# A change to a kernel

A Trainium2 kernel in raw Bass. Each change is traced through the code before it is run; then its result is given, and at the end why.

## The inputs

From the reference program:

~~~python
kernel_name = 'mk_seq_postln_d2_jaxref_r8_8b5587'
~~~

The reference program's inputs, by name, type and shape:

~~~text
L0_attn_x: float32 [16, 256, 128]
L0_attn_Wq: float32 [128, 128]
L0_attn_Wk: float32 [128, 128]
L0_attn_Wv: float32 [128, 128]
L0_attn_Eq: float32 [129, 8]
L0_attn_Ek: float32 [129, 8]
L0_attn_Ev: float32 [129, 8]
L0_ffn_Wqkv: float32 [6, 128, 3072]
L0_ffn_q_scale: float32 [6, 64]
L0_ffn_k_scale: float32 [6, 64]
L0_ffn_Wo: float32 [6, 1024, 128]
L0_ffn_ln_g: float32 [6, 128]
L0_ffn_ln_b: float32 [6, 128]
L0_ffn_W1: float32 [6, 128, 682]
L0_ffn_b1: float32 [6, 682]
L0_ffn_W2: float32 [6, 341, 128]
L0_ffn_b2: float32 [6, 128]
L1_attn_Wqkv: float32 [128, 384]
L1_attn_bqkv: float32 [384]
L1_attn_Wout: float32 [128, 128]
L1_attn_bout: float32 [128]
L1_ffn_gate_w: float32 [128, 8]
L1_ffn_w1: float32 [8, 128, 64]
L1_ffn_b1: float32 [8, 64]
L1_ffn_w2: float32 [8, 64, 128]
L1_ffn_b2: float32 [8, 128]
~~~

## The kernel

This version passes the check below. Parts that the changes do not touch are left out, as marked.

~~~python
from contextlib import ExitStack
import numpy as np
import concourse.bass as bass
from concourse import mybir
F32 = mybir.dt.float32
BF16 = mybir.dt.bfloat16
F32R = mybir.dt.float32r
ALU = mybir.AluOpType
ACT = mybir.ActivationFunctionType
AX = mybir.AxisListType
P = 128
B, S, D = 16, 256, 128
LT = S // P
NT = B * LT
H, HD = 16, 8
SCALE_A = 1.0 / HD ** 0.5
# ... lines 17 to 19 left out
LB = P // HD
NLB = P // LB
NG, GC = 4, P // 4
TABW = NREX - LB + 1
DEPTH, BH, BD, WIN = 6, 16, 64, 32
# ... lines 25 to 43 left out
    part, channel = p[:, None, None] // GC, p[:, None, None] % GC
# ... lines 45 to 51 left out
    half = np.arange(0, BD, 2, dtype=f)
# ... lines 53 to 78 left out
    at, count = {}, {}
    bank_of = {name: k % banks for k, name in enumerate(orders["loop"])}
    for part, order in orders.items():
        at[part], count[part] = {}, [0] * banks
# ... lines 83 to 87 left out
    first, loop = count["first"], count["loop"]
# ... lines 89 to 93 left out
def build_program(nc, T, out, stop=99):
    ctx = ExitStack()
    with ctx:
        def sb(stack, name, shape, dt=F32):
            return stack.enter_context(nc.sbuf_tensor(name, shape, dt))
        def sem(name):
            return ctx.enter_context(nc.semaphore(name))
# ... lines 101 to 106 left out
        gmask = sb(ctx, "gmask", [P, LB])
        ones = sb(ctx, "ones", [P, P])
        neghalf = sb(ctx, "neghalf", [P, LB])
        pause = sb(ctx, "pause", [P, 1])
        xcur = sb(ctx, "xcur", [P, LT, D])
        xT = sb(ctx, "xT", [P, S])
        psum = ctx.enter_context(nc.psum_tensor("psum", [P, 8, 512], F32))
        bank = [psum[:, i, :] for i in range(8)]
# ... lines 115 to 119 left out
        with ExitStack() as st:
# ... lines 121 to 251 left out
            x_copied, ring_full, ring_free = sem("a_x_copied"), [sem("a_ring_full0"), sem("a_ring_full1")], \
# ... lines 253 to 255 left out
            turn_full, turn_out, diag_ok, high_ok, queries_ok, values_ok = (
# ... lines 257 to 260 left out
            with nc.Block() as block:
# ... lines 262 to 279 left out
                def _(pe):
                    def sequence(part, b):
                        def room(name):
                            r, number = ring_fill(part, b, name)
                            pe.wait_ge(ring_free[r], number)
                            return ring[r], ring_full[r]
                        def out_of(name):
                            r, number = ring_fill(part, b, name)
                            pe.wait_ge(ring_free[r], number + 1)
                        def turn_x():
                            pe.wait_ge(x_copied, 1 if part == "first" else b + 2)
                            r, full = room("x")
                            for t in range(LT):
                                last = nc.tensor.transpose(r[:, t * P:(t + 1) * P], xcur[:, t, :], ident[:, :])
                            last.then_inc(full, 1)
                        def project_groups(names, rep):
                            for name in names:
                                r, full = room(name)
                                for j in range(2):
                                    last = nc.tensor.matmul(r[:, j * S:(j + 1) * S],
                                                            rep[:, 2 * name[1] + j, :, :].rearrange("p a c -> p (a c)"),
                                                            xT[:, :], start=(j == 0), stop=(j == 1), skip_group_check=True)
                                last.then_inc(full, 1)
                        def project_v():
                            r, full = room("v")
                            for t in range(LT):
                                last = nc.tensor.matmul(r[:, t * D:(t + 1) * D], xT[:, t * P:(t + 1) * P], wv[:, :],
                                                        start=(t == 0), stop=(t == 1), skip_group_check=True)
                            last.then_inc(full, 1)
                        def spread_block(name):
                            if name is None:
                                return
                            sums, parts, of = (sum_q, q_next, qs) if name[0] == "qb" else (sum_k, k_parts, ks)
# ... lines 313 to 330 left out
                        def scores(s, blocks=()):
                            lt, hq = s // 4, s % 4
# ... lines 333 to 339 left out
                            for mt in range(LT):
                                o = score[s % 2][:, mt, :].rearrange("p (h m) -> p h m", h=4)
                                hs = slice(hq * 4, hq * 4 + 4)
                                nc.tensor.matmul(o, q_parts[:, hq, lt * P:(lt + 1) * P], k_diag[:, hs, mt * P:(mt + 1) * P],
                                                 start=True, stop=False, skip_group_check=True)
                                for n in range(NLB):
                                    blk = mt * NLB + n
                                    v = lt * P - blk * LB + S - LB
                                    nc.tensor.matmul(o[:, :, n * LB:(n + 1) * LB], eq_tab[:, v:v + P],
                                                     k_blk[:, hs, blk * LB:(blk + 1) * LB], start=False, stop=False,
                                                     skip_group_check=True)
# ... lines 351 to 370 left out
                        def outputs(g):
                            pe.wait_ge(turn_out, b * 8 + 2 * g + 2)
                            lt, hh = g // 2, g % 2
                            if g == 0:
                                pe.wait_ge(values_ok, b + 1)
                            for n, name in enumerate(y(g)):
                                r, full = room(name)
                                for j in range(2):
                                    blk = lt * NLB + 2 * n + j
                                    for mt in range(LT):
                                        w = probsT[:, mt, 2 * n + j, :, :].rearrange("p h l -> p (h l)")
                                        c = hh * (1 + VW)
                                        last = nc.tensor.matmul(r[:, j * YW:(j + 1) * YW], w, values[:, mt, blk, c:c + YW],
                                                                start=(j == 0 and mt == 0), stop=(j == 1 and mt == 1),
                                                                skip_group_check=True)
# ... lines 386 to 395 left out
                        ahead = part == "loop"
# ... lines 397 to 435 left out
                def _(act):
                    def sequence(part, b):
                        def take(name):
                            r, number = ring_fill(part, b, name)
                            act.wait_ge(ring_full[r], number)
                            return ring[r], ring_free[r]
                        def turned_x():
                            r, free = take("x")
                            nc.scalar.copy(xT[:, :], r[:, 0:S]).then_inc(free, 1)
                        def high_parts(names, parts):
                            for name in names:
                                r, _ = take(name)
                                nc.scalar.copy(parts[:, 2 * name[1]:2 * name[1] + 2, :],
                                               r.rearrange("p (g s) -> p g s", g=2)).then_inc(high_ok, 1)
                        def next_queries():
                            for name in qs:
                                r, number = ring_fill(part, b, name)
                                act.wait_ge(ring_free[r], number + 1)
                            nc.scalar.copy(q_parts[:, :, :], q_next[:, :, :].bitcast(F32)).then_inc(queries_ok, 1)
                        def projected_v():
                            r, free = take("v")
                            nc.scalar.copy(v_next[:, :, :].rearrange("p t c -> p (t c)"), r[:, 0:LT * D]).then_inc(free, 1)
# ... lines 458 to 469 left out
                        def exps(s):
                            act.wait_ge(bias_ok, b * 8 + s + 1)
                            for h in range(4):
                                last = nc.scalar.activation(
                                    probs[:, s % 2, h, :].rearrange("p (t m) -> p t m", t=LT),
                                    score[s % 2][:, :, h * P:(h + 1) * P], ACT.Exp,
                                    bias=nbias[:, s % 2, h:h + 1], scale=SCALE_A)
                            last.then_inc(exp_done, 1)
# ... lines 478 to 483 left out
                        if part == "first":
                            turned_x()
                            high_parts(qs, q_next)
                            high_parts(ks, k_parts)
                            projected_v()
                            next_queries()
                            next_values()
                            return
                        ahead = part == "loop"
                        exps(0)
                        if ahead:
                            turned_x()
                        for s in range(1, 8):
                            exps(s)
                            if s == 3 and ahead:
                                projected_v()
                            if s < 7:
                                turns(s - 1)
                            if s == 1 and ahead:
# ... lines 503 to 513 stand in the diff
                        sequence("loop", b)
                    sequence("last", B - 1)
                @block.vector
                def _(dve):
                    for f in ring_free:
                        dve.sem_inc(f, 1)
                    def sequence(part, b):
                        def take(name):
                            r, number = ring_fill(part, b, name)
                            dve.wait_ge(ring_full[r], number)
                            return ring[r], ring_free[r]
                        def maxima(s):
# ... lines 526 to 530 left out
                            nc.vector.tensor_scalar(nbias[:, s % 2, :], nmax[:, s % 2, :], -SCALE_A, None,
                                                    ALU.mult).then_inc(bias_ok, 1)
                        def low_parts(names, parts, rows):
                            for name in names:
                                r, free = take(name)
                                dve.wait_ge(high_ok, (0 if part == "first" else b * 4 + 4)
                                            + (qs + ks).index(name) + 1)
                                gs = slice(2 * name[1], 2 * name[1] + 2)
                                for at in rows:
                                    last = nc.vector.tensor_tensor(parts[at, gs, :],
                                                                   r[at].rearrange("p (g s) -> p g s", g=2),
                                                                   parts[at, gs, :].bitcast(F32), ALU.subtract)
                                last.then_inc(free, 1)
                        def blocks(names, blk):
                            for name in names:
                                r, free = take(name)
                                nc.vector.tensor_tensor(
                                    blk[:, 2 * name[1]:2 * name[1] + 2, :].rearrange("p h (n l) -> p (h n) l", l=LB),
                                    r.rearrange("p (n l) -> p n l", l=LB),
                                    gmask[:, None, :].broadcast_to((P, 2 * S // LB, LB)), ALU.mult).then_inc(free, 1)
                        def relative_keys(lt):
                            for name in rk(lt):
# ... lines 553 to 555 left out
                                nc.vector.tensor_tensor(
# ... lines 557 to 559 left out
                                    ALU.add).then_inc(free, 1)
                        def outputs(g):
                            for n, name in enumerate(y(g)):
# ... lines 563 to 565 left out
                                nc.vector.tensor_tensor(ymask[:, 2 * n:2 * n + 2, :], r[:, :, 1 - hh:YW - hh],
                                                        own[:, None, hh * VW:hh * VW + 24 * HD]
                                                        .broadcast_to((P, 2, 24 * HD)), ALU.mult).then_inc(ymask_ok, 1)
# ... lines 569 to 571 left out
                            nc.vector.tensor_reduce(ysum[:, :, :], ymask[:, :, :].rearrange("p n (g d) -> p n d g", d=HD),
                                                    AX.X, ALU.add).then_inc(ysum_ok, 1)
                            dve.wait_ge(ysum_ok, b * 4 + g + 1)
                            nc.vector.tensor_tensor(yout[:, bass.ds(b * 4 + g, 1), :].rearrange("p a (n d) -> p (a n) d", d=HD),
                                                    ysum[:, :, :], rsum[:, g % 2, :, None].broadcast_to((P, 8, HD)),
                                                    ALU.mult).then_inc(yout_ok, 1)
# ... lines 578 to 584 left out
                        ahead = part == "loop"
# ... lines 586 to 620 left out
                def _(sp):
                    with sp.Fori(0, B) as b:
                        for g in range(4):
                            lt, hh = g // 2, g % 2
# ... lines 625 to 703 left out
        with ExitStack() as st:
# ... lines 705 to 722 left out
            rot, qk = sb(st, "b_rot", [P, 2, 16, BD]), sb(st, "b_qk", [P, 2, 16, BD])
# ... lines 724 to 744 left out
            x_copied, x_full, hi_done, lo_done = sem("b_x_copied"), sem("b_x_full"), sem("b_hi_done"), sem("b_lo_done")
# ... lines 746 to 821 left out
            with nc.Block() as block:
# ... lines 823 to 879 left out
                        def room(part, b, name):
                            i, number = ring_fill(part, l, b, name)
                            pe.wait_ge(ring_free[i], number)
                            return ring[i], ring_full[i]
                        def out_of(part, b, name):
                            i, number = ring_fill(part, l, b, name)
                            pe.wait_ge(ring_free[i], number + 1)
                        def turn_x(seq):
                            pe.wait_ge(x_copied, 16 * (seq + 1))
                            for t in range(LT):
                                last = nc.tensor.transpose(bank[0][:, t * P:(t + 1) * P], xcur[:, t, :], ident[:, :])
                            last.then_inc(x_full, 1)
# ... lines 892 to 1091 left out
                def _(act):
                    with act.Fori(0, DEPTH) as l:
# ... lines 1094 to 1098 left out
                        def take(part, b, name):
                            i, number = ring_fill(part, l, b, name)
                            act.wait_ge(ring_full[i], number)
                            return ring[i], ring_free[i]
# ... lines 1103 to 1137 left out
                        def exps(s, m):
                            act.wait_ge(sub_done, m)
                            if s % 2:
                                nc.scalar.activation(pp[:, :, P - WIN:P], pp0[:, :, :], ACT.Exp)
                            nc.scalar.activation(pr[:, s % 2, :, :], pr[:, s % 2, :, :], ACT.Exp).then_inc(exp_done, 1)
# ... lines 1143 to 1165 left out
                        def gates(i, q):
                            for k, c in ((0, 0), (0, 1), (2, 2)):
# ... lines 1168 to 1170 left out
                                last = nc.scalar.activation(gel[0:w, q, c, :], r, ACT.Gelu,
                                                            bias=b1[0:w, 3 + c:4 + c])
# ... lines 1173 to 1190 left out
                def _(dve):
# ... lines 1192 to 1196 left out
                    with dve.Fori(0, DEPTH) as l:
# ... lines 1198 to 1203 left out
                        def take(part, b, name):
                            i, number = ring_fill(part, l, b, name)
                            dve.wait_ge(ring_full[i], number)
                            return ring[i], ring_free[i]
# ... lines 1208 to 1256 left out
                        def residual(part, b, s, m):
                            r, free = take(part, b, ("w", s))
                            xt = X[:, bass.ds(b * 2 * LT + s // SEQ * LT + s % 2, 1), :].rearrange("p a c -> p (a c)")
                            nc.vector.tensor_tensor(xt, r[:, 0:D], xt, ALU.add).then_inc(x_attn, 1)
                            dve.wait_ge(x_attn, m + 1)
                            dve.sem_inc(free, 1)
                        def normalise(part, b, s, m):
                            for half in range(2):
                                r, free = take(part, b, (f"o{half}", s))
                                r4 = r[:, 0:4 * (BD + 1)].rearrange("p (h d) -> p h d", h=4)
                                hs = slice(4 * half, 4 * half + 4)
                                nc.vector.reciprocal(rs[:, hs], r4[:, :, BD]).then_inc(rs_done, 1)
                                dve.wait_ge(rs_done, 2 * (m - 1) + half + 1)
                                nc.vector.tensor_tensor(o[:, hs, :], r4[:, :, 0:BD],
                                                        rs[:, hs, None].broadcast_to((P, 4, BD)),
                                                        ALU.mult).then_inc(o_done, 1)
                                dve.wait_ge(o_done, 2 * (m - 1) + half + 1)
                                dve.sem_inc(free, 1)
# ... lines 1275 to 1295 left out
                        def norm_x(part, i, pair, q):
# ... lines 1297 to 1307 left out
                            nc.vector.tensor_scalar(fvar[:, q, :], mv[:, q, :, 1], EPS, None,
                                                    ALU.add).then_inc(var_done, 1)
                        def scale_x(part, i, pair, q):
# ... lines 1311 to 1313 left out
                            for t in range(LT):
                                nc.vector.tensor_scalar(xn[:, q, t, :], xs[:, t, :], mv[:, q, t, 0:1],
                                                        frstd[:, q, t:t + 1], ALU.subtract,
                                                        ALU.mult).then_inc(xn_done, 1)
                            dve.wait_ge(xn_done, n * 4 + 2 * q + 2)
                            dve.sem_inc(fr_free[q], 1)
# ... lines 1320 to 1331 left out
                        def pair_residual(part, i, q):
                            dve.wait_ge(fr_full[q], pair_fill(part, l, i, "out"))
                            xt = X[:, bass.ds(i * 2 * LT + q * LT, LT), :]
                            nc.vector.tensor_tensor(xt, fring[q][:, 0:S].rearrange("p (t c) -> p t c", t=LT), xt,
                                                    ALU.add).then_inc(x_ffn, 1)
                            dve.wait_ge(x_ffn, B + (l * NP + i) * 2 + q + 1)
                            dve.sem_inc(fr_free[q], 1)
                        def pair_slot(part, i):
                            ahead = {"first": 0, "loop": i + 1, "last": None}[part]
                            if part != "last":
                                for q in range(2):
                                    norm_x(part, i, ahead, q)
                                for q in range(2):
                                    scale_x(part, i, ahead, q)
# ... lines 1346 to 1350 left out
                        dve.wait_ge(wf_ld, (l + 1) * 16 * N_WF)
                        pair_slot("first", 0)
                        with dve.Fori(0, NP - 1) as i:
                            pair_slot("loop", i)
                        pair_slot("last", NP - 1)
        layer_norm("ln2", residual=XR)
        if stop == 2:
# ... lines 1358 to 1372 stand in the diff
            nmax = sb(st, "c_nmax", [P, 2, 4])
            rsum = sb(st, "c_rsum", [P, H])
            o = sb(st, "c_o", [P, H, HD])
            oT = sb(st, "c_oT", [P, P])
            ld = sem("c_ld")
            with nc.Block() as block:
                @block.sync
                def _(sp):
# ... lines 1381 to 1395 stand in the diff
                @block.vector
# ... lines 1397 to 1404 stand in the diff
            CSLOTS = {"first": range(-4, 0), "loop": range(NSC), "last": range(NSC)}
# ... lines 1406 to 1420 stand in the diff
                        fills.append(("w", j // 4))
                return fills
# ... lines 1423 to 1430 stand in the diff
            with nc.Block() as block:
                @block.gpsimd
                def _(pool):
                    with pool.Fori(0, B // 2) as b:
# ... lines 1435 to 1445 stand in the diff
                    def slots(part, b):
                        def room(name):
                            _, number = misc_fill(part, b, name)
                            pe.wait_ge(misc_free, number)
                            return misc
                        def out_of(name):
                            _, number = misc_fill(part, b, name)
                            pe.wait_ge(misc_free, number + 1)
                        def turn_x(q, seq):
                            pe.wait_ge(x_copied, seq + 1)
                            r = room(("x", q))
# ... lines 1457 to 1469 stand in the diff
                                last = nc.tensor.matmul(r[:, t * D:(t + 1) * D], xT[:, t * P:(t + 1) * P],
                                                        wqkv_c[:, 2 * D:3 * D], start=(t == 0), stop=(t == 1),
                                                        skip_group_check=True)
                            last.then_inc(misc_full, 1)
                        def scores(s, m):
                            q, lt, hq = s // CS, s % CS // 4, s % 4
                            if cvalid(part, s - 2):
                                pe.wait_ge(exp_done, m - 2)
# ... lines 1478 to 1488 stand in the diff
                                    mask = mask_in if mt == lt else mask_all
                                    last = nc.tensor.matmul(sc.rearrange("p (h m) -> p h m", h=4), ident80[:, :],
                                                            mask[:, None, :].broadcast_to((P, 4, P)),
                                                            start=False, stop=True, skip_group_check=True)
                            last.then_inc(score_full, 1)
                        def turn(s, m):
                            pe.wait_ge(exp_done, m)
                            if cvalid(part, s - 1):
# ... lines 1497 to 1502 left out
                        def outputs(s, m):
                            q, hq, tile = s // CS, s % 4, s // 4
                            pe.wait_ge(turn_out, m)
                            if hq == 0 and not (part == "first"):
                                pe.wait_ge(o_ok, b * 4 + tile)
                            for h in range(4):
                                hh = hq * 4 + h
                                for mt in range(LT):
                                    last = nc.tensor.matmul(o_bank[:, hh * (HD + 1):(hh + 1) * (HD + 1)],
                                                            probsT[:, s % 2, mt, h, :], vones[:, q % 2, mt, hh, :],
                                                            start=(hh == 0 and mt == 0), stop=(hh == H - 1 and mt == 1),
                                                            skip_group_check=True)
                            if hq == 3:
                                last.then_inc(o_full, 1)
                        def turn_outputs(tile):
                            pe.wait_ge(o_ok, b * 4 + tile + 1)
                            r = room(("oT", tile))
                            nc.tensor.transpose(r[:, 0:P], o[:, :, :].rearrange("p h d -> p (h d)"),
                                                ident[:, :]).then_inc(misc_full, 1)
                        def project_out(tile):
                            out_of(("oT", tile))
                            r = room(("w", tile))
                            nc.tensor.matmul(r[:, 0:D], oT[:, :], wout[:, :], start=True, stop=False)
                            nc.tensor.matmul(r[:, 0:D], ones[0:1, :], bias_o[:, :], start=False,
# ... lines 1527 to 1533 stand in the diff
                                scores(j + 4, m + 4)
                            if cvalid(part, j + 3):
                                turn(j + 3, m + 3)
# ... lines 1537 to 1547 stand in the diff
                                turn_outputs((j + 1) // 4)
                            if j % 4 == 3 and cvalid(part, j):
                                project_out(j // 4)
                    slots("first", 0)
                    with pe.Fori(0, B // 2 - 1) as b:
                        slots("loop", b)
                    slots("last", B // 2 - 1)
                @block.scalar
                def _(act):
                    def slots(part, b):
                        def take(name):
                            _, number = misc_fill(part, b, name)
                            act.wait_ge(misc_full, number)
# ... lines 1561 to 1572 stand in the diff
                                last = nc.scalar.activation(
                                    probs[:, s % 2, h, :].rearrange("p (t m) -> p t m", t=LT),
                                    score[s % 2][:, :, h * P:(h + 1) * P], ACT.Exp, bias=nmax[:, s % 2, h:h + 1])
                            last.then_inc(exp_done, 1)
                        def turns(s, m):
                            act.wait_ge(turn_full, m)
                            for mt in range(LT):
                                last = nc.scalar.copy(probsT[:, s % 2, mt, :, :],
                                                      turned[mt].rearrange("p (h l) -> p h l", h=4))
# ... lines 1582 to 1600 stand in the diff
                    slots("last", B // 2 - 1)
                @block.vector
                def _(dve):
                    dve.sem_inc(misc_free, 1)
                    def slots(part, b):
                        def take(name):
                            _, number = misc_fill(part, b, name)
                            dve.wait_ge(misc_full, number)
                        def maxima(s, m):
                            dve.wait_ge(score_full, m)
# ... lines 1611 to 1616 stand in the diff
                                                    misc[:, 0:LT * D].rearrange("p (t h d) -> p t h d", t=LT, h=H),
                                                    bias_v[:, :].rearrange("p (h d) -> p h d", h=H)[:, None, :, :]
                                                    .broadcast_to((P, LT, H, HD)), ALU.add).then_inc(misc_free, 1)
                        def normalise(tile):
                            n = b * 4 + tile + 1
                            dve.wait_ge(o_full, n)
                            r3 = o_bank[:, 0:H * (HD + 1)].rearrange("p (h d) -> p h d", h=H)
                            nc.vector.reciprocal(rsum[:, :], r3[:, :, 0]).then_inc(rsum_ok, 1)
                            dve.wait_ge(rsum_ok, n)
                            nc.vector.tensor_tensor(o[:, :, :], r3[:, :, 1:HD + 1],
                                                    rsum[:, :, None].broadcast_to((P, H, HD)),
                                                    ALU.mult).then_inc(o_ok, 1)
                        def turned_outputs(tile):
                            take(("oT", tile))
                            nc.vector.tensor_copy(oT[:, :], misc[:, 0:P]).then_inc(misc_free, 1)
                        def residual(tile):
# ... lines 1633 to 1646 stand in the diff
                                turned_outputs((j + 1) // 4)
                            if j % 4 == 3 and cvalid(part, j):
                                residual(j // 4)
                    slots("first", 0)
                    with dve.Fori(0, B // 2 - 1) as b:
                        slots("loop", b)
                    slots("last", B // 2 - 1)
# ... lines 1654 to 1656 left out
        with ExitStack() as st:
# ... lines 1658 to 1660 left out
            w2 = sb(st, "d_w2", [P, NPR, D])
            b2 = sb(st, "d_b2", [NEXP, D])
# ... lines 1663 to 1673 left out
            ld = sem("d_ld")
            x_copied, xT_full, xT_ok, lg_full, ct_full, ct_ok = (
                sem(f"d_{n}") for n in ("x_copied", "xT_full", "xT_ok", "lg_full", "ct_full", "ct_ok"))
# ... lines 1677 to 1679 left out
            with nc.Block() as block:
                @block.sync
                def _(sp):
                    sp.dma_start(gate_w[:, :], T["L1_ffn_gate_w"]).then_inc(ld, 16)
                    sp.dma_start(lower[:, :, :].rearrange("p a c -> p (a c)"), T["lower"]).then_inc(ld, 16)
                    sp.dma_start(w1[:, :, :], T["L1_ffn_w1"].rearrange("e d h -> d e h")).then_inc(ld, 16)
                    sp.dma_start(b1[:, :], T["L1_ffn_b1"].rearrange("(a e) h -> (e h) a", e=2),
                                 allow_slow_non_contiguous=True).then_inc(ld, 16)
                    sp.dma_start(w2[:, :, :], T["L1_ffn_w2"].rearrange("(a e) h d -> (e h) a d", e=2)).then_inc(ld, 16)
                    sp.dma_start(b2[:, :], T["L1_ffn_b2"]).then_inc(ld, 16)
                    sp.dma_start(rows[:, :, :].rearrange("p a c -> p (a c)"), T["expert_rows"]).then_inc(ld, 16)
                    sp.wait_ge(ld, 16 * 7)
            xT_b, lg_b, ct_b = bank[0], bank[1], bank[2]
            with nc.Block() as block:
                @block.gpsimd
                def _(pool):
                    with pool.Fori(0, B) as b:
                        nc.gpsimd.tensor_copy(xcur[:, :, :], X[:, bass.ds(b * LT, LT), :]).then_inc(x_copied, 1)
                        pool.wait_ge(xT_full, b + 1)
                @block.tensor
                def _(pe):
                    with pe.Fori(0, B) as b:
                        pe.wait_ge(x_copied, b + 1)
# ... lines 1703 to 1715 left out
                def _(act):
                    with act.Fori(0, B) as b:
                        act.wait_ge(xT_full, b + 1)
                        nc.scalar.copy(xT[:, :], xT_b[:, 0:S])
                        nc.scalar.copy(xT_all[:, bass.ds(b * S, S)], xT_b[:, 0:S]).then_inc(xT_ok, 1)
                        for t in range(LT):
                            act.wait_ge(max_ok, b * LT + t + 1)
                            nc.scalar.activation(gexp[:, :], lg_b[:, t * NEXP:(t + 1) * NEXP], ACT.Exp,
                                                 bias=gmax[:, 0:1], accum_out=gsum[:, 0:1]).then_inc(exp_ok, 1)
                        act.wait_ge(ct_full, b + 1)
                        nc.scalar.copy(coefT_all[:, bass.ds(b * S, S)], ct_b[0:NEXP, 0:S]).then_inc(ct_ok, 1)
                @block.vector
                def _(dve):
                    with dve.Fori(0, B) as b:
                        dve.wait_ge(lg_full, b + 1)
                        for t in range(LT):
# ... lines 1732 to 1737 left out
                            nc.vector.tensor_scalar(gate[:, :], gexp[:, :], grec[:, 0:1], None, ALU.mult).then_inc(gate_ok, 1)
# ... lines 1739 to 1744 left out
                            nc.vector.tensor_tensor(equal[:, :, :], equal[:, :, :], lower[:, :, :], ALU.mult).then_inc(cmp_ok, 1)
# ... lines 1746 to 1760 left out
            with nc.Block() as block:
# ... lines 1762 to 1767 left out
                def _(pe):
                    with pe.Fori(0, B) as b:
                        for a in range(NPR):
                            last = nc.tensor.matmul(h_b[:, a // 2, (a % 2) * S:(a % 2) * S + S],
                                                    w1[:, 2 * a:2 * a + 2, :].rearrange("p e h -> p (e h)"),
                                                    xT_all[:, bass.ds(b * S, S)], start=(a % 2 == 0), stop=(a % 2 == 1),
                                                    skip_group_check=True)
                        last.then_inc(h_full, 1)
                        pe.wait_ge(c_copied, b + 1)
                        for a in range(NPR):
                            last = nc.tensor.matmul(cb_b[:, a // 2, (a % 2) * S:(a % 2) * S + S], rows[:, a, :],
                                                    coefT[:, :], start=(a % 2 == 0), stop=(a % 2 == 1),
                                                    skip_group_check=True)
# ... lines 1781 to 1834 left out
~~~

## The check

Each version is built for the chip and then run in the instruction-level simulator with its race detector on. The run must end, and the outputs must be finite and agree with the reference within bounds. A version can fail by a data race, a semaphore race, a deadlock, NaN or inf, wrong values, a read of memory that it has not written, or a refusal by the build. The simulator fills memory that was never written with NaN and refuses most reads of bytes that still belong to an earlier tile.

## Change 1, to the kernel above

~~~diff
--- before.py
+++ after.py
@@ -503,11 +503,10 @@
                                 high_parts(qs, q_next)
                             if s == 2 and ahead:
                                 high_parts(ks, k_parts)
-                        if ahead:
-                            next_queries()
                         turns(6)
                         turns(7)
                         if ahead:
+                            next_queries()
                             next_values()
                     sequence("first", 0)
                     with act.Fori(0, B - 1) as b:
@@ -1358,15 +1357,16 @@
             return store_stream("stop")
         with ExitStack() as st:
             wqkv_c = sb(st, "c_wqkv", [P, 3 * D])
-            bias_q, bias_k = sb(st, "c_bias_q", [P, 1]), sb(st, "c_bias_k", [P, 1])
+            wq_rep, wk_rep = (sb(st, n, [P, NG, 4, GC]) for n in ("c_wq_rep", "c_wk_rep"))
+            bias_q, bias_k = sb(st, "c_bias_q", [P, NG]), sb(st, "c_bias_k", [P, NG])
+            head_rows = sb(st, "c_head_rows", [P, 4])
             bias_v, bias_o = sb(st, "c_bias_v", [P, D]), sb(st, "c_bias_o", [1, D])
             wout = sb(st, "c_wout", [P, D])
-            kmask = sb(st, "c_kmask", [P, H])
             mask0 = sb(st, "c_mask0", [P, P])
             mask_in, mask_all = sb(st, "c_mask_in", [P, P], BF16), sb(st, "c_mask_all", [P, P], BF16)
             ident80 = sb(st, "c_ident80", [P, P], BF16)
-            qT, kT = sb(st, "c_qT", [P, 2, S]), sb(st, "c_kT", [P, S])
-            k_diag = sb(st, "c_k_diag", [P, 2, H, S])
+            q_parts, k_parts = sb(st, "c_q_parts", [P, 2, NG, S], F32R), sb(st, "c_k_parts", [P, NG, S], F32R)
+            k_diag = sb(st, "c_k_diag", [P, 2, H, S], F32R)
             vones = sb(st, "c_vones", [P, 2, LT, H, HD + 1])
             probs = sb(st, "c_probs", [P, 2, 4, S])
             probsT = sb(st, "c_probsT", [P, 2, LT, 4, P])
@@ -1381,15 +1381,17 @@
                     bq = T["L1_attn_bqkv"]
                     sp.dma_start(wqkv_c[:, :], T["L1_attn_Wqkv"]).then_inc(ld, 16)
                     sp.dma_start(wout[:, :], T["L1_attn_Wout"]).then_inc(ld, 16)
-                    sp.dma_start(bias_q[:, :], bq[0:D].rearrange("(p a) -> p a", a=1),
-                                 allow_slow_non_contiguous=True).then_inc(ld, 16)
-                    sp.dma_start(bias_k[:, :], bq[D:2 * D].rearrange("(p a) -> p a", a=1),
-                                 allow_slow_non_contiguous=True).then_inc(ld, 16)
+                    for t, bias in ((0, bias_q), (1, bias_k)):
+                        for copy in range(4):
+                            sp.dma_start(bias[copy * GC:(copy + 1) * GC, :],
+                                         bq[t * D:(t + 1) * D].rearrange("(g c) -> c g", g=NG),
+                                         allow_slow_non_contiguous=True).then_inc(ld, 16)
+                    sp.dma_start(head_rows[:, :], T["head_rows"]).then_inc(ld, 16)
                     sp.dma_start(bias_v[:, :],
                                  bq[2 * D:3 * D].rearrange("(a p) -> a p", a=1).broadcast_to((P, D))).then_inc(ld, 16)
                     sp.dma_start(bias_o[:, :], T["L1_attn_bout"].rearrange("(a p) -> a p", a=1)).then_inc(ld, 16)
                     sp.dma_start(mask0[:, :], T["causal"]).then_inc(ld, 16)
-                    sp.wait_ge(ld, 16 * 7)
+                    sp.wait_ge(ld, 16 * 14)
                 @block.gpsimd
                 def _(pool):
                     nc.gpsimd.memset(vones[:, :, :, :, :], 1.0)
@@ -1397,8 +1399,12 @@
                 def _(dve):
                     nc.vector.memset(mask_all[:, :], -125.0)
                     nc.vector.tensor_scalar(ident80[:, :], ident[:, :], 80.0, None, ALU.mult)
-                    nc.vector.tensor_scalar(kmask[:, :], gmask[:, :], SCALE_A, None, ALU.mult)
-                    dve.wait_ge(ld, 16 * 7)
+                    dve.wait_ge(ld, 16 * 14)
+                    for t, rep in ((0, wq_rep), (1, wk_rep)):
+                        w = wqkv_c[:, t * D:(t + 1) * D].rearrange("p (g c) -> p g c", g=NG)[:, :, None, :]
+                        nc.vector.tensor_scalar(rep[:, :, :, :], w.broadcast_to((P, NG, 4, GC)),
+                                                1.0 if t == 0 else SCALE_A, None, ALU.mult)
+                    nc.vector.tensor_scalar(bias_k[:, :], bias_k[:, :], SCALE_A, None, ALU.mult)
                     nc.vector.tensor_copy(mask_in[:, :], mask0[:, :])
             CS = 4 * LT
             NSC = 2 * CS
@@ -1406,15 +1412,17 @@
             def cvalid(part, step):
                 return {"first": step >= 0, "loop": True, "last": step < NSC}[part]
             def prepares(part, s):
-                what = {4: "x", 5: "qk", 0: "v"}.get(s % CS)
-                q = s // CS + (what != "v")
-                return (what, q) if what and cvalid(part, s) and cvalid(part, q * CS) and (part != "first" or q == 0) else None
+                what = {2: "x", 3: "k0", 4: "k1", 5: "q0", 6: "q1", 0: "v"}.get(s % CS)
+                q = s // CS + (what != "v") + (2 if part == "first" else 0)
+                return (what, q) if what and cvalid(part, s) and cvalid(part, q * CS) else None
+            def sequence_of(part, b, q):
+                return q - 2 if part == "first" else b * 2 + q
             def misc_fills(part):
-                fills = [("x", 2), ("qk", 2)] if part == "first" else []
+                fills = [(what, 2) for what in ("x", "k0", "k1", "q0", "q1")] if part == "first" else []
                 for j in CSLOTS[part]:
                     if prepares(part, j + 4):
                         what, q = prepares(part, j + 4)
-                        fills.append((what, 2 if part == "first" else q))
+                        fills.append((what, q))
                     if (j + 1) % 4 == 3 and cvalid(part, j + 1):
                         fills.append(("oT", (j + 1) // 4))
                     if j % 4 == 3 and cvalid(part, j):
@@ -1423,8 +1431,8 @@
             misc_fill, _ = ring_plan({part: misc_fills(part) for part in CSLOTS}, 1)
             o_bank, misc = bank[0], bank[1]
             score, turned = [psum[:, 2:4, :], psum[:, 4:6, :]], bank[6:8]
-            x_copied, misc_full, misc_free, k_ok, diag_ok = (sem("c_x_copied"), sem("c_misc_full"), sem("c_misc_free"),
-                                                             sem("c_k_ok"), sem("c_diag_ok"))
+            x_copied, misc_full, misc_free, high_ok, k_ok, diag_ok = (
+                sem(f"c_{n}") for n in ("x_copied", "misc_full", "misc_free", "high_ok", "k_ok", "diag_ok"))
             score_full, max_ok, exp_done = sem("c_score_full"), sem("c_max_ok"), sem("c_exp_done")
             turn_full, turn_out, o_full = sem("c_turn_full"), sem("c_turn_out"), sem("c_o_full")
             rsum_ok, o_ok = sem("c_rsum_ok"), sem("c_o_ok")
@@ -1435,11 +1443,11 @@
                         for q in range(2):
                             nc.gpsimd.tensor_copy(xcur[:, :, :],
                                                   X[:, bass.ds(b * 2 * LT + q * LT, LT), :]).then_inc(x_copied, 1)
-                            for hq in range(4):
-                                pool.wait_ge(k_ok, b * 2 + q + 1)
-                                hs = slice(hq * 4, hq * 4 + 4)
-                                nc.gpsimd.tensor_tensor(k_diag[:, q, hs, :], kT[:, None, :].broadcast_to((P, 4, S)),
-                                                        kmask[:, hs, None].broadcast_to((P, 4, S)),
+                            for hq in range(NG):
+                                pool.wait_ge(k_ok, (b * 2 + q) * 2 + hq // 2 + 1)
+                                nc.gpsimd.tensor_tensor(k_diag[:, q, hq * 4:hq * 4 + 4, :],
+                                                        k_parts[:, hq:hq + 1, :].bitcast(F32).broadcast_to((P, 4, S)),
+                                                        head_rows[:, :, None].broadcast_to((P, 4, S)),
                                                         ALU.mult).then_inc(diag_ok, 1)
                 @block.tensor
                 def _(pe):
@@ -1457,13 +1465,16 @@
                             for t in range(LT):
                                 last = nc.tensor.transpose(r[:, t * P:(t + 1) * P], xcur[:, t, :], ident[:, :])
                             last.then_inc(misc_full, 1)
-                        def project_qk(q):
-                            out_of(("x", q))
-                            r = room(("qk", q))
-                            nc.tensor.matmul(r[:, 0:S], wqkv_c[:, 0:D], xT[:, :], start=True, stop=False,
-                                             skip_group_check=True)
-                            nc.tensor.matmul(r[:, S:2 * S], wqkv_c[:, D:2 * D], xT[:, :], start=False, stop=True,
-                                             skip_group_check=True).then_inc(misc_full, 1)
+                        def project_groups(what, q):
+                            if what == "k0":
+                                out_of(("x", q))
+                            rep, g = {"q": wq_rep, "k": wk_rep}[what[0]], 2 * int(what[1])
+                            r = room((what, q))
+                            for j in range(2):
+                                last = nc.tensor.matmul(r[:, j * S:(j + 1) * S],
+                                                        rep[:, g + j, :, :].rearrange("p a c -> p (a c)"), xT[:, :],
+                                                        start=(j == 0), stop=(j == 1), skip_group_check=True)
+                            last.then_inc(misc_full, 1)
                         def project_v(q):
                             r = room(("v", q))
                             for t in range(LT):
@@ -1478,11 +1489,11 @@
                             if lt == 0:
                                 pe.wait_ge(diag_ok, (b * 2 + q) * 4 + hq + 1)
                                 if hq == 0:
-                                    out_of(("qk", 2 if part == "first" else q))
+                                    out_of(("q1", 2 if part == "first" else q))
                             for mt in range(LT):
                                 sc = score[s % 2][:, mt, :]
                                 last = nc.tensor.matmul(sc.rearrange("p (h m) -> p h m", h=4),
-                                                        qT[:, q % 2, lt * P:(lt + 1) * P],
+                                                        q_parts[:, q % 2, hq, lt * P:(lt + 1) * P],
                                                         k_diag[:, q % 2, hq * 4:hq * 4 + 4, mt * P:(mt + 1) * P],
                                                         start=True, stop=(mt < lt), skip_group_check=True)
                                 if mt >= lt:
@@ -1527,7 +1538,8 @@
                                              stop=True).then_inc(misc_full, 1)
                         if part == "first":
                             turn_x(2, 0)
-                            project_qk(2)
+                            for what in ("k0", "k1", "q0", "q1"):
+                                project_groups(what, 2)
                         for j in CSLOTS[part]:
                             m = b * NSC + j + 1
                             if cvalid(part, j + 4):
@@ -1537,11 +1549,11 @@
                             if prepares(part, j + 4):
                                 what, q = prepares(part, j + 4)
                                 if what == "x":
-                                    turn_x(q, b * 2 + q)
-                                elif what == "qk":
-                                    project_qk(q)
+                                    turn_x(q, sequence_of(part, b, q))
+                                elif what != "v":
+                                    project_groups(what, q)
                                 else:
-                                    project_v(2 if part == "first" else q)
+                                    project_v(q)
                             if cvalid(part, j + 2):
                                 outputs(j + 2, m + 2)
                             if (j + 1) % 4 == 3 and cvalid(part, j + 1):
@@ -1561,12 +1573,15 @@
                         def turned_x(q):
                             take(("x", q))
                             nc.scalar.copy(xT[:, :], misc[:, 0:S]).then_inc(misc_free, 1)
-                        def projected_qk(q):
-                            take(("qk", q))
-                            nc.scalar.activation(kT[:, :], misc[:, S:2 * S], ACT.Identity,
-                                                 bias=bias_k[:, 0:1]).then_inc(k_ok, 1)
-                            nc.scalar.activation(qT[:, q % 2, :], misc[:, 0:S], ACT.Identity,
-                                                 bias=bias_q[:, 0:1]).then_inc(misc_free, 1)
+                        def high_parts(what, q):
+                            take((what, q))
+                            parts = k_parts if what[0] == "k" else q_parts[:, q % 2, :, :]
+                            bias = bias_k if what[0] == "k" else bias_q
+                            for j in range(2):
+                                g = 2 * int(what[1]) + j
+                                last = nc.scalar.activation(parts[:, g, :], misc[:, j * S:(j + 1) * S], ACT.Identity,
+                                                            bias=bias[:, g:g + 1])
+                            last.then_inc(high_ok, 1)
                         def exps(s, m):
                             act.wait_ge(max_ok, m)
                             for h in range(4):
@@ -1582,19 +1597,20 @@
                             last.then_inc(turn_out, 1)
                         if part == "first":
                             turned_x(2)
-                            projected_qk(2)
+                            for what in ("k0", "k1", "q0", "q1"):
+                                high_parts(what, 2)
                         for j in CSLOTS[part]:
                             m = b * NSC + j + 1
                             if cvalid(part, j + 3):
                                 turns(j + 3, m + 3)
-                            if cvalid(part, j + 4):
-                                exps(j + 4, m + 4)
                             if prepares(part, j + 4):
                                 what, q = prepares(part, j + 4)
                                 if what == "x":
                                     turned_x(q)
-                                elif what == "qk":
-                                    projected_qk(q)
+                                elif what != "v":
+                                    high_parts(what, q)
+                            if cvalid(part, j + 4):
+                                exps(j + 4, m + 4)
                     slots("first", 0)
                     with act.Fori(0, B // 2 - 1) as b:
                         slots("loop", b)
@@ -1611,6 +1627,21 @@
                             nc.vector.tensor_reduce(nmax[:, s % 2, :],
                                                     score[s % 2].rearrange("p t (h m) -> p h t m", h=4),
                                                     AX.XY, ALU.max, negate=True).then_inc(max_ok, 1)
+                        def low_parts(what, q):
+                            take((what, q))
+                            half, of_k = int(what[1]), what[0] == "k"
+                            parts, bias = (k_parts, bias_k) if of_k else (q_parts[:, q % 2, :, :], bias_q)
+                            dve.wait_ge(high_ok, sequence_of(part, b, q) * 4 + ("k0", "k1", "q0", "q1").index(what) + 1)
+                            for j in range(2):
+                                g = 2 * half + j
+                                for at in ([slice(GC, 2 * GC), slice(3 * GC, P)] if of_k else [slice(2 * GC, P)]):
+                                    last = nc.vector.scalar_tensor_tensor(
+                                        parts[at, g, :], misc[at, j * S:(j + 1) * S], bias[at, g:g + 1],
+                                        parts[at, g, :].bitcast(F32), ALU.add, ALU.subtract)
+                            last.then_inc(misc_free, 1)
+                            if of_k:
+                                dve.wait_ge(misc_free, misc_fill(part, b, (what, q))[1] + 1)
+                                dve.sem_inc(k_ok, 1)
                         def projected_v(q):
                             take(("v", q))
                             nc.vector.tensor_tensor(vones[:, q % 2, :, :, 1:HD + 1],
@@ -1633,14 +1664,19 @@
                             take(("w", tile))
                             xt = X[:, bass.ds(b * 2 * LT + tile, 1), :].rearrange("p a c -> p (a c)")
                             nc.vector.tensor_tensor(xt, misc[:, 0:D], xt, ALU.add).then_inc(misc_free, 1)
+                        if part == "first":
+                            for what in ("k0", "k1", "q0", "q1"):
+                                low_parts(what, 2)
                         for j in CSLOTS[part]:
                             m = b * NSC + j + 1
                             if cvalid(part, j + 4):
                                 maxima(j + 4, m + 4)
                             if prepares(part, j + 4):
                                 what, q = prepares(part, j + 4)
-                                if what == "v":
-                                    projected_v(2 if part == "first" else q)
+                                if what[0] in "kq":
+                                    low_parts(what, q)
+                                elif what == "v":
+                                    projected_v(q)
                             if (j + 2) % 4 == 3 and cvalid(part, j + 2):
                                 normalise((j + 2) // 4)
                             if (j + 1) % 4 == 3 and cvalid(part, j + 1):
~~~

### Trace

1. The hunks, in order.
- Phase a, ACT `sequence`: `next_queries()` moves from before `turns(6)` to after `turns(7)`.
- Phase c allocations: `wq_rep`, `wk_rep`, `head_rows`, [P,4] biases, `q_parts` [P,2,4,256] and `k_parts` [P,4,256], both F32R. `k_diag` becomes F32R. `qT`, `kT` and `kmask` go.
- Setup: 14 DMAs. DVE builds the reps and scales `bias_k`.
- Plan: `prepares`, `sequence_of` and `misc_fills` get x, k0, k1, q0, q1, v at s%8 = 2, 3, 4, 5, 6, 0.
- Semaphores: `high_ok` is added.
- Pool: diag per group, two `k_ok` counts per sequence.
- PE: `project_groups`, `scores` on `q_parts`, waits on `("q1", ..)`.
- ACT: `high_parts`, placed before `exps`.
- DVE: `low_parts`.

2. Moved `next_queries`. Could `q_parts` be overwritten too early, or PE be blocked? The copy now runs later, and `exps(7)` still precedes it through `bias_ok`, which follows the score reads. `turns(6)` and `turns(7)` read nothing that the copy writes. The next writer of `q_next` is `high_parts(qs, q_next)` on the same ACT queue, in the next sequence. A deadlock would need PE to wait on `queries_ok` before issuing turn 6 or 7; that PE tail is left out. The printed ACT code puts `exps(0)` at the head of each sequence, so the first need for new queries is in the next sequence. Nothing printed shows a cycle.

3. Load count: 2 weights + 2*4 bias copies + `head_rows` + `bias_v`, `bias_o`, `mask0` = 14, and both waits use `16 * 14`. Every wait takes the full total, so no intermediate count is trusted. `bias[copy*32:(copy+1)*32, :]` receives "c g" of shape [32,4], so row copy*32+c, column g holds channel g*32+c.

4. Reps: `w` is [P,4,1,32], broadcast to [P,4,4,32], written after the `ld` wait. Rep g, column a*32+c is weight column g*32+c, the same order as the bias. K weights and `bias_k` are both scaled by SCALE_A, which replaces the scale in `kmask`. The in-place `bias_k` scaling has no earlier DVE writer. The readers are in the next Block. `T["head_rows"]` is defined in left-out code and not changed here; a [P,4] mask of (p%32)//8 fits its use.

5. Arithmetic. Q rows 0-63 are high and 64-127 low. K rows 0-31 and 64-95 are high, 32-63 and 96-127 low. The 128-row contraction gives qh*kh + qh*kl + ql*kh + ql*kl, the full product. `low_parts` computes (misc + bias) - parts, and ACT's Identity gave misc + bias rounded on writing. Correct.

6. Operand legality. `scalar_tensor_tensor` has one PSUM tensor, one SBUF tensor and a [P,1] scalar at the same start partitions (32, 96 or 64). The Trainium skill's PSUM page allows VectorE at most one PSUM tensor input, which holds. Pool reads `k_parts` and `head_rows`, both SBUF. In `scores`, stationary and moving operands are both F32R, with 512 output columns in one bank. The rep and `xT` are both plain F32.

7. The plan by hand.
- First (j -4..-1, s 0..3), after x, k0, k1, q0, q1 with q=2: s=0 v q=2; s=2 x q=3; s=3 k0 q=3. `sequence_of` gives 0 for q=2 and 1 for q=3.
- Loop (s 4..19): 4 k1, 5 q0, 6 q1, 8 v, all q=1; 10 x, 11 k0, 12 k1, 13 q0, 14 q1, 16 v, all q=2; 18 x and 19 k0 with q=3.
- q=3 is sequence 2b+3, which is q=1 of b+1, and its k1 comes at s=4 there.
- Last, b=7: k1, q0, q1, v for q=1, sequence 15. The x at s=10 is dropped, since `cvalid("last", 16)` is false.

Are any names repeated, or absent from the loop's order? The loop has x{2,3}, k0{2,3}, k1, q0, q1, v{1,2}, and oT and w 0..3. Names are unique, and every first or last name is among them. `out_of(("x", q))` for k0 always has x in the same part. `scores(8)` uses ("q1",1), `scores(16)` ("q1",2), first's s=0 ("q1",2): all present.

8. `misc_free` counts. DVE starts it at 1, so fill n leaves it at n+1. x is released by ACT; k, q, v, oT and w by DVE, once each. `high_parts` only increments `high_ok`. PE's next fill waits on the previous release, so `low_parts`' wait on number+1 can be met only by its own increment: a later increment needs a later fill. `high_ok` for sequence 1, k1 is 1*4+2 = 6, after 4 for sequence 0 and one for k0. It agrees.

9. Bank `misc`: ACT and DVE both read it. DVE waits on `high_ok`, raised by the second activation, and ScalarE's queue is strict FIFO. No overlap remains between ACT, DVE and PE.

10. `k_parts` has one buffer. Could ACT's k0 of sequence 1 overwrite it under Pool? k0 is at s=3, after PE issued `turn_x` at s=2, which waited on `x_copied` >= 2. Pool issues that copy after all four diags of sequence 0, and `scores(3)` waits `diag_ok` >= 4 before k0. Closed. Pool waits for sequence 0 are 1, 1, 2, 2: groups 0-1 after k0, 2-3 after k1. The extra wait on `misc_free` before `sem_inc(k_ok)` makes this a completion signal.

11. `q_parts` and `k_diag`, two buffers. Q of sequence 2 arrives at s=13; buffer 0's scores ended at s=7, and PE matmuls complete in order, so `misc_full` covers them. `k_diag` buffer 0 is rewritten after k0 at s=11, also past s=7. `xT`: the last reader is v at s=8, the next write comes after x at s=10. `xcur`: Pool rewrites it after `k_ok`, which follows the transposes.

12. `vones`: v is at slot 4 and `outputs(8)` at slot 6. PE's `turn(9)` in slot 6 waits on `exp_done` for 9, which follows `maxima(9)`, after `projected_v` on DVE. This order is kept, and likewise for q=2 in first.

13. Deadlock, slot 7: PE issues scores(11), turn(10), k0, outputs(9), w1. ACT does turns(10), high k0, exps(11). DVE does maxima(11), low k0, residual 1. turn(10) needs exps(10) from the preceding slot; k0 needs oT1 freed in slot 6; high k0 needs only PE; low k0 needs high k0; w1 needs low k0. exps(11) follows on ACT and nothing earlier in the slot needs it. In slot 4, scores(8) needs `diag_ok` from k0 at s=3 of the first part, or at s=19 of the preceding loop pass, and q1 at slot 2. No cycle. The first part's chain x, k0, k1, q0, q1 alternates the same way.

14. Space grows by about 13 KiB over a phase whose `k_diag` is 32 KiB. The total cannot be formed, but the growth is small against 208 KiB.

15. Forecast. The riskiest new access is the rewrite of the single `k_parts` while Pool may read it; the `x_copied` and `diag_ok` waits close it. What is left is the hidden PE tail in phase a and the hidden `head_rows` table. Nothing printed fails, so the version is expected to pass.

Verdict before the run: it passes the check (chance of passing: 85 in 100).

### Result

The version passed the check.

## Why change 1 passed

A near version failed with a data race:

~~~text
PsumBankConflict: PSUM bank conflict (core 0): DVE READ(psum) and the earlier Activation READ(psum) both use PSUM bank 1, partitions 32-63, and nothing orders them: the earlier instruction is Activation instruction #5390 and engine DVE is only synchronized with Activation instructions through #5389.
Prior Instruction I-7653 : ACT Activation out=[dt.float32r@c_k_parts_set+256:[[1024, 128], [1, 256]]] in=[dt.float32@psum_set+768:[[4096, 128], [1, 256]], dt.float32@c_bias_k_set+1:[[4, 128], [1, 1]], 1, 0] func=ActivationFunctionType.Identity  update:S[c_high_ok]++1
[cut]
~~~

From that version to this one:

~~~diff
--- before.py
+++ after.py
@@ -1580,6 +1580,7 @@
                             for j in range(2):
                                 g = 2 * int(what[1]) + j
-                                nc.scalar.activation(parts[:, g, :], misc[:, j * S:(j + 1) * S], ACT.Identity,
-                                                     bias=bias[:, g:g + 1]).then_inc(high_ok, 1)
+                                last = nc.scalar.activation(parts[:, g, :], misc[:, j * S:(j + 1) * S], ACT.Identity,
+                                                            bias=bias[:, g:g + 1])
+                            last.then_inc(high_ok, 1)
                         def exps(s, m):
                             act.wait_ge(max_ok, m)
@@ -1631,8 +1632,7 @@
                             half, of_k = int(what[1]), what[0] == "k"
                             parts, bias = (k_parts, bias_k) if of_k else (q_parts[:, q % 2, :, :], bias_q)
-                            n = sequence_of(part, b, q) * 8 + (0 if of_k else 4) + 2 * half
+                            dve.wait_ge(high_ok, sequence_of(part, b, q) * 4 + ("k0", "k1", "q0", "q1").index(what) + 1)
                             for j in range(2):
                                 g = 2 * half + j
-                                dve.wait_ge(high_ok, n + j + 1)
                                 for at in ([slice(GC, 2 * GC), slice(3 * GC, P)] if of_k else [slice(2 * GC, P)]):
                                     last = nc.vector.scalar_tensor_tensor(
@@ -1641,5 +1641,6 @@
                             last.then_inc(misc_free, 1)
                             if of_k:
-                                nc.vector.memset(pause[:, :], 0.0).then_inc(k_ok, 1)
+                                dve.wait_ge(misc_free, misc_fill(part, b, (what, q))[1] + 1)
+                                dve.sem_inc(k_ok, 1)
                         def projected_v(q):
                             take(("v", q))
~~~

The fragile place is PSUM bank 1, `misc`. ACT reads it in `high_parts` and DVE in `low_parts`, and both halves (`j` = 0, 1) share that bank. In the near version each activation raised `high_ok`, and DVE waited `n + j + 1`. DVE could therefore read half 0 while ACT still read half 1.

The message fits. Activation #5390 reads `psum_set+768`, which is 512 + 256, the second half of bank 1. It writes `c_k_parts_set+256`, group 1. DVE is synchronized only through #5389. Partitions 32-63 match `slice(GC, 2 * GC)`. The DVE instruction itself is cut, so its being the `j` = 0 `scalar_tensor_tensor` is likely.

The passing version increments once, with `last.then_inc(high_ok, 1)` after both activations. DVE waits `sequence_of(part, b, q) * 4 + ("k0", "k1", "q0", "q1").index(what) + 1` before its first PSUM read. The four fills of a sequence give four counts.

The deciding rule is in the message and in the Trainium skill's PSUM page: two engines may not access one bank and quadrant together, disjoint columns and two reads included. That page measured ScalarE-read against VectorE-read as a collision with wrong data, so the near version's fault would matter on a chip (not run). The PE's next fill waits for `misc_free`, which `low_parts` raises last.

The trace in hindsight. The forecast was right. Step 9 decided it: DVE waits for the increment on the second activation, so ACT and DVE never read bank 1 together. Step 8 supports it with the count 1*4+2 = 6 and one `misc_free` release per fill. Recounted: 14 loads, fills at s%8 = 2 to 6 and 0, and about 13 KiB of growth. Step 2 rested on the left-out PE tail of phase a and step 4 on the unseen `head_rows` table; the pass settles both for the simulator. It also settles step 14's unformed space total.

To carry over. When two engines read one PSUM bank in pieces and are ordered by a semaphore, check that every read by the one is ordered against every read by the other of that bank and quadrant, as here where the second engine's first read waits for the first engine's last, and not only against the matching piece.
